# A change to a kernel

A Trainium2 kernel in raw Bass. Each change is traced through the code before it is run; then its result is given, and at the end why.

## The inputs

The reference program's inputs, by name, type and shape:

~~~text
r_dense_x: float32 [2048, 128]
ids: int32 [2048, 26]
tbl_0: float32 [1250, 128]
tbl_1: float32 [125000, 128]
tbl_2: float32 [1000, 128]
tbl_3: float32 [1000, 128]
tbl_4: float32 [12500, 128]
tbl_5: float32 [1250, 128]
tbl_6: float32 [12500, 128]
tbl_7: float32 [12500, 128]
tbl_8: float32 [1250, 128]
tbl_9: float32 [1250, 128]
tbl_10: float32 [12500, 128]
tbl_11: float32 [12500, 128]
tbl_12: float32 [1250, 128]
tbl_13: float32 [12500, 128]
tbl_14: float32 [1000, 128]
tbl_15: float32 [1000, 128]
tbl_16: float32 [12500, 128]
tbl_17: float32 [1000, 128]
tbl_18: float32 [12500, 128]
tbl_19: float32 [1250, 128]
tbl_20: float32 [1250, 128]
tbl_21: float32 [1250, 128]
tbl_22: float32 [1000, 128]
tbl_23: float32 [1000, 128]
tbl_24: float32 [1250, 128]
tbl_25: float32 [1000, 128]
W_top1: float32 [479, 512]
b_top1: float32 [512]
W_top2: float32 [512, 256]
b_top2: float32 [256]
W_top3: float32 [256, 1]
~~~

## The kernel

This version passes the check below.

~~~python
from contextlib import ExitStack
import numpy as np
import concourse.bass as bass
from concourse import mybir
F32 = mybir.dt.float32
F32R = mybir.dt.float32r
I32 = mybir.dt.int32
ALU = mybir.AluOpType
ACT = mybir.ActivationFunctionType
P = 128
D = 128
TABLES = 26
F = TABLES + 1
HID1, HID2 = 512, 256
HALF = 2 * P
TILES, HALVES = 16, 8
VROWS, SPRAYED = 125, 112
CHUNKS = [8] * 8
KEPT = len(CHUNKS)
CHUNK_AT = [sum(CHUNKS[:n]) for n in range(KEPT + 1)]
UNIT = 2
UNITS = CHUNK_AT[KEPT] // UNIT
HOTS = 10
IDS = 3
PAIRS = (KEPT + 1) // 2
PAIR = [range(2 * p, min(2 * p + 2, KEPT)) for p in range(PAIRS)]
WHOLE_FIRST = 4
SPLIT_AT = {n: i for i, n in enumerate([*range(WHOLE_FIRST, KEPT), *range(WHOLE_FIRST)])}
SIZES = sorted(set(CHUNKS))
ROW_NO_AT = {n: sum(SIZES[:i]) for i, n in enumerate(SIZES)}
GATHERED = TABLES - KEPT
GROUPS = [range(f, min(f + 4, GATHERED)) for f in range(0, GATHERED, 4)]
TURNS = len(GROUPS)
ROWS = 14
FEATS = 2
FPAD = 32
FOUR = 3 * FPAD + F
BATCH = 8
BATCHES = 4
WIDTH = 3
RECTS = [(3, 5), (6, 8), (9, 11), (12, 14), (15, 18), (18, 20), (21, 24), (24, 26), (1, 2)]
RECT_AT = [sum(x[1] for x in RECTS[:n]) for n in range(len(RECTS))]
LAST_BY_SP, LAST_BY_ACT, LAST_BY_POOL = (0, 1, 2), (3, 4, 8), (5, 6, 7)
ZP_CHUNKS = 4
PACK = 16 * len(RECTS)
OUTS = 7
def feat_turns():
    order = [("ids", 0, n) for n in range(PAIRS)]
    for n in range(PAIRS):
        order += [("pair", 0, n), ("tile", 0, n)]
    order += [("tile", 0, PAIRS), ("ids", 1, 0), ("ids", 1, 1)]
    for t in range(1, TILES):
        h = t // 2
        if t % 2 == 0:
            order += [("tile", t, 0), ("pair", h, 2), ("tile", t, 1), ("ids", h + 1, 0), ("tile", t, 2),
                      ("ids", h + 1, 1), ("pair", h, 3), ("tile", t, 3), ("tile", t, 4)]
        elif h + 1 < HALVES:
            order += [("tile", t, 0), ("tile", t, 1), ("ids", h + 1, 2), ("tile", t, 2), ("pair", h + 1, 0),
                      ("tile", t, 3), ("ids", h + 1, 3), ("pair", h + 1, 1), ("tile", t, 4)]
        else:
            order += [("tile", t, n) for n in range(TURNS)]
    return {x: n for n, x in enumerate(x for x in order if x[0] == "tile" or x[1] < HALVES)}
FEAT_AT = feat_turns()
def units_before(h, n):
    return UNITS * h + CHUNK_AT[n] // UNIT
def row_at(t, f):
    return (GATHERED * t + f) % ROWS
def turns_before(t, f):
    x = GATHERED * t + f - ROWS
    return 0 if x < 0 else TURNS * (x // GATHERED) + x % GATHERED // 4 + 1
def bass_dlrm_tower(nc, dense_t, ids_gathered, ids_kept, gathered, kept, w1, b1, w2, b2, w3, out):
    with ExitStack() as ctx:
        def sb(name, shape, dt=F32):
            return ctx.enter_context(nc.sbuf_tensor(name, shape, dt))
        def lo(name, shape):
            at = (nc.sbuf_base + 31) // 32 * 32
            part = ctx.enter_context(nc.sbuf_tensor(name, shape, F32R, align_bytes=32))
            return part, nc.alloc_sbuf_tensor_at(f"{name}_before", shape, F32, offset=at)
        def pb(name, shape):
            return ctx.enter_context(nc.psum_tensor(name, shape, F32))
        def sem(name):
            return ctx.enter_context(nc.semaphore(name))
        ident, ident_r = sb("ident", [P, P]), sb("ident_r", [P, PAIRS], F32R)
        row_int, row_no = sb("row_int", [P, sum(SIZES)], I32), sb("row_no", [P, sum(SIZES)])
        table_hi = sb("table_hi", [VROWS, CHUNK_AT[KEPT], D], F32R)
        table_lo, table = lo("table_lo", [VROWS, CHUNK_AT[KEPT], D])
        ids_now = sb("ids_now", [P, TILES, GATHERED], I32)
        rows = sb("rows", [P, ROWS, D])
        ids_few = sb("ids_few", [PAIRS, 2, HALF], I32)
        ids_few_no = sb("ids_few_no", [P, 2, HALF], F32R)
        ids_all = sb("ids_all", [P, IDS, 2, HALF])
        hot = sb("hot", [P, HOTS, UNIT, HALF], F32R)
        dense = sb("dense", [P, HALF])
        feat = [sb(f"feat{i}", [P, P * FPAD]) for i in range(FEATS)]
        stage = sb("stage", [P, KEPT, P])
        z = sb("z", [P, TABLES, P])
        zp_hi = sb("zp_hi", [P, ZP_CHUNKS, HALF], F32R)
        zp_lo, zp = zip(*[lo(f"zp_lo{i}", [P, ZP_CHUNKS, HALF]) for i in range(2)])
        w1_hi = sb("w1_hi", [P, ZP_CHUNKS, HID1], F32R)
        w1_lo, w1_sb = lo("w1_lo", [P, ZP_CHUNKS, HID1])
        w2_hi = sb("w2_hi", [P, HID1 // P, HID2], F32R)
        w2_lo, w2_sb = lo("w2_lo", [P, HID1 // P, HID2])
        w3_sb = sb("w3_sb", [P, HID2 // P])
        b1_sb = sb("b1_sb", [P, HID1 // P])
        b2_sb = sb("b2_sb", [P, HID2 // P])
        hid1_hi = sb("hid1_hi", [P, HID1 // P, HALF], F32R)
        hid1_lo, hid1 = lo("hid1_lo", [P, HID1 // P, HALF])
        hid2 = sb("hid2", [P, HID2 // P, HALF])
        y = sb("y", [1, HALF])
        ps_feat = [pb(f"ps_feat{i}", [P, 512]) for i in range(2)]
        ps_gram = [pb(f"ps_gram{i}", [P, BATCH, P]) for i in range(2)]
        ps_mlp = [pb(f"ps_mlp{i}", [P, 512]) for i in range(2)]
        constants_set = sem("constants_set")
        ident_ready = sem("ident_ready")
        row_no_ready = sem("row_no_ready")
        pads_ready = sem("pads_ready")
        weights_landed = sem("weights_landed")
        biases_landed = sem("biases_landed")
        weights_hi, weights_split = sem("weights_hi"), sem("weights_split")
        table_landed = [sem(f"table_landed{n}") for n in range(KEPT)]
        hi_ready, lo_ready = sem("hi_ready"), sem("lo_ready")
        ids_landed = sem("ids_landed")
        rows_landed = [[sem(f"rows_landed{i}_{n}") for n in range(TURNS)] for i in range(2)]
        ids_few_landed, ids_few_ready = sem("ids_few_landed"), sem("ids_few_ready")
        ids_spread = sem("ids_spread")
        dense_landed, dense_put = sem("dense_landed"), sem("dense_put")
        hot_built, hot_free = sem("hot_built"), sem("hot_free")
        turned, emptied = sem("turned"), sem("emptied")
        unstaged = sem("unstaged")
        gram_done = sem("gram_done")
        z_by_act, z_by_dve = sem("z_by_act"), sem("z_by_dve")
        packed = [sem(f"packed{i}") for i in range(4)]
        packed_by_pool = sem("packed_by_pool")
        packed_dense = [sem(f"packed_dense{i}") for i in range(2)]
        zp_hi_ready, zp_lo_ready = sem("zp_hi_ready"), sem("zp_lo_ready")
        hid1_hi_ready, hid1_lo_ready = sem("hid1_hi_ready"), sem("hid1_lo_ready")
        mlp_done, mlp_copied = sem("mlp_done"), sem("mlp_copied")
        y_written = sem("y_written")
        last_gram = ps_gram[0][:].rearrange("p (i a) b -> p i (a b)", i=2)
        block = ctx.enter_context(nc.Block())
        def mlp_bank(at):
            n = at - OUTS * (HALVES - 1)
            return ps_feat[n] if n in (0, 1) else last_gram[:, n - 2, :] if n in (2, 3) else ps_mlp[at % 2]
        def feature(t, first, stop):
            return feat[t % FEATS][:].rearrange("d (c j f) -> d f j c", j=4, f=FPAD)[:, first:stop, :, :]
        def by_group(x):
            return x.rearrange("d f (j c) -> d f j c", j=4)
        def load_table(eng, n):
            x = kept[n].rearrange("(p c) d -> p (c d)", c=CHUNKS[n])
            for rows_of in (slice(0, SPRAYED), slice(SPRAYED, VROWS)):
                eng.dma_start(table[rows_of, CHUNK_AT[n]:CHUNK_AT[n + 1], :].rearrange("p c d -> p (c d)"),
                              x[rows_of, :]).then_inc(table_landed[n], 16)
        def pack_rects(eng, t, rects, done=None):
            h, q = t // 2, 32 * (t % 4)
            eng.wait_ge(z_by_act, BATCHES * (t + 1))
            eng.wait_ge(z_by_dve, BATCHES * (t + 1))
            for i in rects:
                (g, height), at = RECTS[i], RECT_AT[i]
                eng.dma_start(zp[h % 2][at:at + height, 0:WIDTH, P * (t % 2):P * (t % 2 + 1)],
                              z[q:q + height, g - 1:g - 1 + WIDTH, :]).then_inc(done or packed[t % 4], 16)
        @block.sync
        def _(sp):
            def load_ids(h):
                if h > 0:
                    sp.wait_ge(ids_few_ready, h)
                sp.dma_start(ids_few[:], ids_kept[:, h * HALF:(h + 1) * HALF].rearrange("(p k) s -> p k s", k=2)
                             ).then_inc(ids_few_landed, 16)
            def load_dense(h):
                if h > 0:
                    sp.wait_ge(dense_put, 2 * h)
                sp.dma_start(dense[:], dense_t[:, h * HALF:(h + 1) * HALF]).then_inc(dense_landed, 16)
            def pack(t):
                h = t // 2
                if t % 2 == 0:
                    if h >= 2:
                        sp.wait_ge(mlp_done, OUTS * (h - 2) + HID1 // P)
                    sp.dma_start(zp[h % 2][:, ZP_CHUNKS - 1, :], dense_t[:, h * HALF:(h + 1) * HALF]
                                 ).then_inc(packed_dense[h % 2], 16)
                pack_rects(sp, t, range(len(RECTS)) if t < TILES - 1 else LAST_BY_SP)
            load_ids(0)
            for n in range(KEPT):
                load_table(sp, n)
            load_dense(0)
            load_ids(1)
            sp.dma_start(w1_sb[:], w1).then_inc(weights_landed, 16)
            sp.dma_start(w2_sb[:], w2.rearrange("(k p) m -> p k m", p=P)).then_inc(weights_landed, 16)
            sp.dma_start(w3_sb[:], w3).then_inc(biases_landed, 16)
            sp.dma_start(b1_sb[:], b1).then_inc(biases_landed, 16)
            sp.dma_start(b2_sb[:], b2).then_inc(biases_landed, 16)
            load_dense(1)
            for t in range(2, TILES + 2):
                h = t // 2
                more = h + 1 < HALVES
                if t % 2 == 0 and more:
                    load_ids(h + 1)
                pack(t - 2)
                if t % 2 == 1 and more:
                    load_dense(h + 1)
        @block.gpsimd
        def _(pool):
            for n in SIZES:
                nc.gpsimd.iota(row_int[:, ROW_NO_AT[n]:ROW_NO_AT[n] + n], [[1, n]], base=0, channel_multiplier=n
                               ).then_inc(row_no_ready, 1)
            pool.wait_ge(constants_set, 1)
            nc.gpsimd.affine_select(out=ident[:], in_=ident[:], compare_op=ALU.not_equal, fill=1.0, base=0,
                                    pattern=[[-1, P]], channel_multiplier=1).then_inc(ident_ready, 1)
            pool.wait_ge(ids_landed, 16)
            for t in range(TILES):
                for n, group in enumerate(GROUPS):
                    if turns_before(t, group.stop - 1) > 0:
                        pool.wait_ge(turned, turns_before(t, group.stop - 1))
                    for f in group:
                        nc.gpsimd.indirect_dma_start(
                            rows[:, row_at(t, f), :], None, gathered[f],
                            bass.IndirectOffsetOnAxis(ap=ids_now[:, t, f:f + 1], axis=0),
                        ).then_inc(rows_landed[t % 2][n], 16)
            pack_rects(pool, TILES - 1, LAST_BY_POOL, packed_by_pool)
        @block.tensor
        def _(pe):
            def bank_free(at):
                if at >= 2:
                    pe.wait_ge(emptied, at - 1)
            def turn(t, n):
                at = FEAT_AT["tile", t, n]
                pe.wait_ge(rows_landed[t % 2][n], 16 * len(GROUPS[n]) * (t // 2 + 1))
                bank_free(at)
                for k, f in enumerate(GROUPS[n]):
                    mm = nc.tensor.transpose(ps_feat[at % 2][:, k * P:(k + 1) * P], rows[:, row_at(t, f), :], ident[:])
                mm.then_inc(turned, 1)
            def spread_ids(h, p):
                if h >= HALVES:
                    return
                at = FEAT_AT["ids", h, p]
                if p == 0:
                    pe.wait_ge(ids_few_ready, h + 1)
                bank_free(at)
                nc.tensor.matmul(ps_feat[at % 2][:], ident_r[:, p:p + 1].broadcast_to([P, P]),
                                 ids_few_no[:].rearrange("p k s -> p (k s)"), start=True, stop=True).then_inc(ids_spread, 1)
            def look_up(h, p):
                if h >= HALVES:
                    return
                at = FEAT_AT["pair", h, p]
                bank_free(at)
                for k, n in enumerate(PAIR[p]):
                    result = ps_feat[at % 2][:, k * HALF:(k + 1) * HALF]
                    whole = h == 0 and n < WHOLE_FIRST
                    if whole:
                        pe.wait_ge(table_landed[n], 16 * 2)
                    elif h <= 1:
                        pe.wait_ge(lo_ready, SPLIT_AT[n] + 1)
                    for i in range(CHUNKS[n] // UNIT):
                        u = units_before(h, n) + i
                        pe.wait_ge(hot_built, u + 1)
                        for c in range(UNIT):
                            ch = UNIT * i + c
                            first, last = ch == 0, ch == CHUNKS[n] - 1
                            columns = hot[0:VROWS, u % HOTS, c, :]
                            if whole:
                                mm = nc.tensor.matmul(result, table[:, CHUNK_AT[n] + ch, :], columns.bitcast(F32),
                                                      start=first, stop=last)
                            else:
                                nc.tensor.matmul(result, table_hi[:, CHUNK_AT[n] + ch, :], columns,
                                                 start=first, stop=False)
                                mm = nc.tensor.matmul(result, table_lo[:, CHUNK_AT[n] + ch, :], columns,
                                                      start=False, stop=last)
                        mm.then_inc(hot_free, 1)
            def products(t, b):
                x = feat[t % FEATS]
                if b == 0:
                    pe.wait_ge(emptied, max(FEAT_AT["tile", t, TURNS - 1], FEAT_AT["pair", t // 2, PAIRS - 1]) + 1)
                    pe.wait_ge(dense_put, t + 1)
                    if t % 2 == 1:
                        pe.wait_ge(unstaged, t // 2 + 1)
                    if t < FEATS:
                        pe.wait_ge(pads_ready, FEATS)
                at = BATCHES * t + b
                if at >= 2:
                    pe.wait_ge(z_by_act, at - 1)
                    pe.wait_ge(z_by_dve, at - 1)
                for c in range(BATCH):
                    four = x[:, P * (BATCH * b + c):P * (BATCH * b + c + 1)]
                    mm = nc.tensor.matmul(ps_gram[at % 2][0:FOUR, c, 0:4 * F], four[:, 0:FOUR],
                                          four.rearrange("d (j f) -> d j f", f=FPAD)[:, :, 0:F], start=True, stop=True)
                mm.then_inc(gram_done, 1)
            def split_matmuls(at, w_hi, w_lo, x_hi, x_lo, n):
                if at >= 2:
                    pe.wait_ge(mlp_copied, at - 1)
                for c in range(ZP_CHUNKS):
                    for k, (w, x) in enumerate([(w_hi, x_hi), (w_hi, x_lo), (w_lo, x_hi)]):
                        mm = nc.tensor.matmul(ps_mlp[at % 2][:, 0:HALF], w[:, c, n * P:(n + 1) * P], x[:, c, :],
                                              start=(c == 0 and k == 0), stop=(c == ZP_CHUNKS - 1 and k == 2))
                mm.then_inc(mlp_done, 1)
            def three(at, w_hi, w_lo, x_hi, x_lo, n, c, first, last):
                for k, (w, x) in enumerate([(w_hi, x_hi), (w_hi, x_lo), (w_lo, x_hi)]):
                    mm = nc.tensor.matmul(mlp_bank(at)[:, 0:HALF], w[:, c, n * P:(n + 1) * P], x[:, c, :],
                                          start=(first and k == 0), stop=(last and k == 2))
                return mm
            def last_layer1_dense():
                h = HALVES - 1
                pe.wait_ge(zp_lo_ready, h + 1)
                pe.wait_ge(emptied, len(FEAT_AT))
                for n in range(HID1 // P):
                    if n == 2:
                        pe.wait_ge(z_by_act, BATCHES * TILES - 1)
                        pe.wait_ge(z_by_dve, BATCHES * TILES - 1)
                    three(OUTS * h + n, w1_hi, w1_lo, zp_hi, zp_lo[h % 2], n, ZP_CHUNKS - 1, True, False)
            def last_layer1():
                h = HALVES - 1
                pe.wait_ge(zp_hi_ready, h + 3)
                for n in range(HID1 // P):
                    result, columns = mlp_bank(OUTS * h + n)[:, 0:HALF], slice(n * P, (n + 1) * P)
                    for c in range(ZP_CHUNKS - 1):
                        for w in (w1_hi, w1_lo):
                            nc.tensor.matmul(result, w[:, c, columns], zp_hi[:, c, :], start=False, stop=False)
                    if n == 0:
                        pe.wait_ge(zp_lo_ready, h + 3)
                    for c in range(ZP_CHUNKS - 1):
                        mm = nc.tensor.matmul(result, w1_hi[:, c, columns], zp_lo[h % 2][:, c, :],
                                              start=False, stop=c == ZP_CHUNKS - 2)
                    mm.then_inc(mlp_done, 1)
            def last_layer2():
                h = HALVES - 1
                at = OUTS * h + HID1 // P
                for c in range(HID1 // P):
                    pe.wait_ge(hid1_lo_ready, HID1 // P * h + c + 1)
                    if c == 0:
                        pe.wait_ge(mlp_copied, OUTS * h)
                    for n in range(HID2 // P):
                        mm = three(at + n, w2_hi, w2_lo, hid1_hi, hid1_lo, n, c, c == 0, c == HID1 // P - 1)
                        if c == HID1 // P - 1:
                            mm.then_inc(mlp_done, 1)
            def layer1(h, n):
                if h < 0:
                    return
                if n == 0:
                    pe.wait_ge(zp_lo_ready, h + 1)
                    if h == 0:
                        pe.wait_ge(weights_split, 1)
                split_matmuls(OUTS * h + n, w1_hi, w1_lo, zp_hi, zp_lo[h % 2], n)
            def layer2(h, n):
                if h < 0:
                    return
                if n == 0:
                    pe.wait_ge(hid1_lo_ready, HID1 // P * (h + 1))
                    if h == 0:
                        pe.wait_ge(weights_split, 2)
                split_matmuls(OUTS * h + HID1 // P + n, w2_hi, w2_lo, hid1_hi, hid1_lo, n)
            def layer3(h):
                if h < 0:
                    return
                if h == 0:
                    pe.wait_ge(biases_landed, 16 * 3)
                at = OUTS * h + OUTS - 1
                pe.wait_ge(mlp_copied, at)
                for c in range(HID2 // P):
                    mm = nc.tensor.matmul(mlp_bank(at)[0:1, 0:HALF], w3_sb[:, c:c + 1], hid2[:, c, :],
                                          start=(c == 0), stop=(c == HID2 // P - 1))
                mm.then_inc(mlp_done, 1)
            def even(t):
                h = t // 2
                products(t - 1, 0)
                turn(t, 0)
                products(t - 1, 1)
                look_up(h, 2)
                turn(t, 1)
                products(t - 1, 2)
                spread_ids(h + 1, 0)
                turn(t, 2)
                products(t - 1, 3)
                spread_ids(h + 1, 1)
                look_up(h, 3)
                turn(t, 3)
                layer2(h - 2, 0)
                turn(t, 4)
                layer2(h - 2, 1)
            def odd(t):
                h = t // 2
                products(t - 1, 0)
                turn(t, 0)
                products(t - 1, 1)
                layer3(h - 2)
                products(t - 1, 2)
                turn(t, 1)
                spread_ids(h + 1, 2)
                products(t - 1, 3)
                layer1(h - 1, 0)
                turn(t, 2)
                look_up(h + 1, 0)
                layer1(h - 1, 1)
                turn(t, 3)
                spread_ids(h + 1, 3)
                layer1(h - 1, 2)
                look_up(h + 1, 1)
                turn(t, 4)
                layer1(h - 1, 3)
            def last_odd(t):
                h = t // 2
                products(t - 1, 0)
                turn(t, 0)
                products(t - 1, 1)
                layer3(h - 2)
                products(t - 1, 2)
                turn(t, 1)
                products(t - 1, 3)
                layer1(h - 1, 0)
                turn(t, 2)
                for n in range(1, HID1 // P):
                    layer1(h - 1, n)
                turn(t, 3)
                turn(t, 4)
            pe.wait_ge(ident_ready, 2)
            for p in range(PAIRS):
                spread_ids(0, p)
            for n in range(PAIRS):
                look_up(0, n)
                turn(0, n)
            turn(0, PAIRS)
            spread_ids(1, 0)
            spread_ids(1, 1)
            odd(1)
            for t in range(2, TILES - 2, 2):
                even(t)
                odd(t + 1)
            even(TILES - 2)
            last_odd(TILES - 1)
            for b in range(BATCHES):
                products(TILES - 1, b)
            last_layer1_dense()
            layer2(HALVES - 2, 0)
            layer2(HALVES - 2, 1)
            layer3(HALVES - 2)
            last_layer1()
            last_layer2()
            layer3(HALVES - 1)
        def copy_products(eng, copy, js, done, t, b):
            at = BATCHES * t + b
            eng.wait_ge(gram_done, at + 1)
            if t >= 4 and b == 0:
                eng.wait_ge(packed[t % 4], PACK * (t // 4))
            q = 32 * (t % 4)
            for j in js:
                op = copy(z[q:q + F, :, 32 * j + BATCH * b:32 * j + BATCH * (b + 1)],
                          ps_gram[at % 2][32 * j:32 * j + F, :, F * j + 1:F * (j + 1)].rearrange("p c g -> p g c"))
            op.then_inc(done, 1)
        @block.scalar
        def _(act):
            copy = nc.scalar.copy
            def empty_turn(t, n):
                at = FEAT_AT["tile", t, n]
                act.wait_ge(turned, TURNS * t + n + 1)
                if t >= FEATS and n == 0:
                    act.wait_ge(gram_done, BATCHES * (t - FEATS + 1))
                group = GROUPS[n]
                copy(feature(t, group.start, group.stop),
                     by_group(ps_feat[at % 2][:, 0:P * len(group)].rearrange("d (f s) -> d f s", s=P))
                     ).then_inc(emptied, 1)
            def empty_pair(h, p):
                if h >= HALVES:
                    return
                at = FEAT_AT["pair", h, p]
                first, stop = PAIR[p].start, PAIR[p].stop
                act.wait_ge(hot_free, units_before(h, stop))
                found = ps_feat[at % 2][:, 0:HALF * len(PAIR[p])].rearrange("d (f s) -> d f s", s=HALF)
                if p == 0 and h >= 1:
                    act.wait_ge(gram_done, BATCHES * (2 * h - 1))
                copy(feature(2 * h, GATHERED + first, GATHERED + stop), by_group(found[:, :, 0:P]))
                if p == 0 and h >= 1:
                    act.wait_ge(unstaged, h)
                copy(stage[:, first:stop, :], found[:, :, P:HALF]).then_inc(emptied, 1)
            def number_ids(h):
                if h >= HALVES:
                    return
                if h == 0:
                    act.wait_ge(constants_set, 2)
                act.wait_ge(ids_few_landed, 16 * (h + 1))
                if h > 0:
                    act.wait_ge(ids_spread, PAIRS * h)
                copy(ids_few_no[0:PAIRS, :, :], ids_few[:]).then_inc(ids_few_ready, 1)
            def empty_ids(h, p):
                if h >= HALVES:
                    return
                at, no = FEAT_AT["ids", h, p], PAIRS * h + p
                act.wait_ge(ids_spread, no + 1)
                if no >= IDS:
                    old = no - IDS
                    act.wait_ge(hot_built, units_before(old // PAIRS, PAIR[old % PAIRS].stop))
                copy(ids_all[:, no % IDS, :, :].rearrange("p k s -> p (k s)"), ps_feat[at % 2][:]).then_inc(emptied, 1)
            def unstage(t):
                act.wait_ge(emptied, FEAT_AT["pair", t // 2, PAIRS - 1] + 1)
                if t >= FEATS:
                    act.wait_ge(gram_done, BATCHES * (t - FEATS + 1))
                copy(feature(t, GATHERED, TABLES), by_group(stage[:])).then_inc(unstaged, 1)
            def take(t, b):
                copy_products(act, copy, (2, 3), z_by_act, t, b)
            def zp_packed(t):
                by_pool = 16 * len(LAST_BY_POOL) if t == TILES - 1 else 0
                act.wait_ge(packed[t % 4], PACK * (t // 4 + 1) - by_pool)
                if by_pool > 0:
                    act.wait_ge(packed_by_pool, by_pool)
            def split_zp(h, chunks=slice(0, ZP_CHUNKS), samples=slice(0, HALF)):
                copy(zp_hi[:, chunks, samples], zp[h % 2][:, chunks, samples]).then_inc(zp_hi_ready, 1)
            def split_half(h):
                if h < 0:
                    return
                if h >= 1:
                    act.wait_ge(mlp_done, OUTS * (h - 1) + HID1 // P)
                zp_packed(2 * h)
                zp_packed(2 * h + 1)
                act.wait_ge(packed_dense[h % 2], 16 * (h // 2 + 1))
                split_zp(h)
            def result1(h, n):
                if h < 0:
                    return
                at = OUTS * h + n
                if n == 0 and h == 0:
                    act.wait_ge(biases_landed, 16 * 3)
                act.wait_ge(mlp_done, at + 1)
                nc.scalar.activation(hid1[:, n, :], mlp_bank(at)[:, 0:HALF], ACT.Relu,
                                     bias=b1_sb[:, n:n + 1]).then_inc(mlp_copied, 1)
                act.wait_ge(mlp_copied, at + 1)
                copy(hid1_hi[:, n, :], hid1[:, n, :]).then_inc(hid1_hi_ready, 1)
            def result2(h, n):
                if h < 0:
                    return
                at = OUTS * h + HID1 // P + n
                act.wait_ge(mlp_done, at + 1)
                nc.scalar.activation(hid2[:, n, :], mlp_bank(at)[:, 0:HALF], ACT.Relu,
                                     bias=b2_sb[:, n:n + 1]).then_inc(mlp_copied, 1)
            def store_y(h):
                if h < 0:
                    return
                at = OUTS * h + OUTS - 1
                act.wait_ge(mlp_done, at + 1)
                if h > 0:
                    act.wait_ge(y_written, 16 * h)
                copy(y[:], mlp_bank(at)[0:1, 0:HALF]).then_inc(mlp_copied, 1)
                act.wait_ge(mlp_copied, at + 1)
                act.dma_start(out[h * HALF:(h + 1) * HALF, :].rearrange("b o -> o b"), y[:]).then_inc(y_written, 16)
            def even(t):
                h = t // 2
                take(t - 1, 0)
                empty_turn(t, 0)
                take(t - 1, 1)
                number_ids(h + 1)
                empty_pair(h, 2)
                empty_turn(t, 1)
                take(t - 1, 2)
                empty_ids(h + 1, 0)
                empty_turn(t, 2)
                take(t - 1, 3)
                empty_ids(h + 1, 1)
                empty_pair(h, 3)
                empty_turn(t, 3)
                result2(h - 2, 0)
                empty_turn(t, 4)
                result2(h - 2, 1)
            def odd(t):
                h = t // 2
                take(t - 1, 0)
                empty_turn(t, 0)
                take(t - 1, 1)
                store_y(h - 2)
                split_half(h - 1)
                take(t - 1, 2)
                empty_turn(t, 1)
                empty_ids(h + 1, 2)
                take(t - 1, 3)
                unstage(t)
                result1(h - 1, 0)
                empty_turn(t, 2)
                empty_pair(h + 1, 0)
                result1(h - 1, 1)
                empty_turn(t, 3)
                empty_ids(h + 1, 3)
                result1(h - 1, 2)
                empty_pair(h + 1, 1)
                empty_turn(t, 4)
                result1(h - 1, 3)
            def last_odd(t):
                h = t // 2
                take(t - 1, 0)
                empty_turn(t, 0)
                take(t - 1, 1)
                store_y(h - 2)
                split_half(h - 1)
                take(t - 1, 2)
                empty_turn(t, 1)
                take(t - 1, 3)
                unstage(t)
                result1(h - 1, 0)
                empty_turn(t, 2)
                for n in range(1, HID1 // P):
                    result1(h - 1, n)
                empty_turn(t, 3)
                empty_turn(t, 4)
            def split_table(n):
                act.wait_ge(table_landed[n], 16 * 2)
                chunks = slice(CHUNK_AT[n], CHUNK_AT[n + 1])
                copy(table_hi[:, chunks, :], table[:, chunks, :]).then_inc(hi_ready, 1)
            act.dma_start(ids_now[:].rearrange("p t f -> p (t f)"), ids_gathered).then_inc(ids_landed, 16)
            act.wait_ge(row_no_ready, len(SIZES))
            copy(row_no[:], row_int[:]).then_inc(row_no_ready, 1)
            number_ids(0)
            for p in range(PAIRS):
                empty_ids(0, p)
            empty_pair(0, 0)
            empty_turn(0, 0)
            for n in (4, 5, 6):
                split_table(n)
            empty_pair(0, 1)
            empty_turn(0, 1)
            for n in (7, 0, 1):
                split_table(n)
            empty_pair(0, 2)
            empty_turn(0, 2)
            number_ids(1)
            for n in (2, 3):
                split_table(n)
            empty_pair(0, 3)
            empty_turn(0, 3)
            empty_turn(0, 4)
            empty_ids(1, 0)
            empty_ids(1, 1)
            odd(1)
            act.wait_ge(weights_landed, 16 * 2)
            copy(w1_hi[:], w1_sb[:]).then_inc(weights_hi, 1)
            for t in range(2, TILES - 2, 2):
                even(t)
                odd(t + 1)
                if t == 2:
                    copy(w2_hi[:], w2_sb[:]).then_inc(weights_hi, 1)
            even(TILES - 2)
            last_odd(TILES - 1)
            h = HALVES - 1
            act.wait_ge(packed_dense[h % 2], 16 * (h // 2 + 1))
            split_zp(h, slice(ZP_CHUNKS - 1, ZP_CHUNKS))
            for b in range(BATCHES):
                take(TILES - 1, b)
            pack_rects(act, TILES - 1, LAST_BY_ACT)
            zp_packed(TILES - 2)
            split_zp(h, slice(0, ZP_CHUNKS - 1), slice(0, P))
            zp_packed(TILES - 1)
            split_zp(h, slice(0, ZP_CHUNKS - 1), slice(P, HALF))
            store_y(h - 1)
            for n in range(HID1 // P):
                result1(h, n)
            result2(h, 0)
            result2(h, 1)
            store_y(h)
            act.wait_ge(y_written, 16 * HALVES)
        @block.vector
        def _(dve):
            copy = nc.vector.tensor_copy
            def rest(lo, x, hi):
                return nc.vector.tensor_tensor(lo, x, hi.bitcast(F32), ALU.subtract)
            def build(h, p):
                if h >= HALVES:
                    return
                dve.wait_ge(emptied, FEAT_AT["ids", h, p] + 1)
                ids = ids_all[:, (PAIRS * h + p) % IDS, :, :]
                for k, n in enumerate(PAIR[p]):
                    no = ROW_NO_AT[CHUNKS[n]]
                    for i in range(CHUNKS[n] // UNIT):
                        u = units_before(h, n) + i
                        if u >= HOTS:
                            dve.wait_ge(hot_free, u - HOTS + 1)
                        for c in range(UNIT):
                            op = nc.vector.tensor_scalar(hot[0:VROWS, u % HOTS, c, :], ids[0:VROWS, k, :],
                                                         row_no[0:VROWS, no + UNIT * i + c:no + UNIT * i + c + 1], None,
                                                         ALU.is_equal)
                        op.then_inc(hot_built, 1)
            def put_dense(t):
                dve.wait_ge(dense_landed, 16 * (t // 2 + 1))
                if t >= FEATS:
                    dve.wait_ge(gram_done, BATCHES * (t - FEATS + 1))
                copy(feature(t, TABLES, F)[:, 0, :, :],
                     dense[:, P * (t % 2):P * (t % 2 + 1)].rearrange("d (j c) -> d j c", j=4)).then_inc(dense_put, 1)
            def take(t, b):
                copy_products(dve, copy, (0, 1), z_by_dve, t, b)
            def rest_zp(h, part=0, chunks=slice(0, ZP_CHUNKS), samples=slice(0, HALF)):
                if h < 0:
                    return
                dve.wait_ge(zp_hi_ready, h + part + 1)
                rest(zp_lo[h % 2][:, chunks, samples], zp[h % 2][:, chunks, samples], zp_hi[:, chunks, samples]
                     ).then_inc(zp_lo_ready, 1)
            def rest_hid1(h, n):
                if h < 0:
                    return
                dve.wait_ge(hid1_hi_ready, HID1 // P * h + n + 1)
                rest(hid1_lo[:, n, :], hid1[:, n, :], hid1_hi[:, n, :]).then_inc(hid1_lo_ready, 1)
            def even(t):
                h = t // 2
                take(t - 1, 0)
                rest_hid1(h - 2, 3)
                take(t - 1, 1)
                build(h, 3)
                take(t - 1, 2)
                put_dense(t)
                take(t - 1, 3)
                build(h + 1, 0)
            def odd(t):
                h = t // 2
                take(t - 1, 0)
                take(t - 1, 1)
                rest_zp(h - 1)
                take(t - 1, 2)
                put_dense(t)
                take(t - 1, 3)
                build(h + 1, 1)
                rest_hid1(h - 1, 0)
                rest_hid1(h - 1, 1)
                build(h + 1, 2)
                rest_hid1(h - 1, 2)
            def last_odd(t):
                h = t // 2
                take(t - 1, 0)
                take(t - 1, 1)
                rest_zp(h - 1)
                take(t - 1, 2)
                put_dense(t)
                take(t - 1, 3)
                for n in range(HID1 // P):
                    rest_hid1(h - 1, n)
            def split_table(n):
                dve.wait_ge(hi_ready, SPLIT_AT[n] + 1)
                if n < WHOLE_FIRST:
                    dve.wait_ge(hot_free, units_before(0, n + 1))
                chunks = slice(CHUNK_AT[n], CHUNK_AT[n + 1])
                rest(table_lo[:, chunks, :], table[:, chunks, :], table_hi[:, chunks, :]).then_inc(lo_ready, 1)
            nc.vector.memset(ident[:], 0.0).then_inc(constants_set, 1)
            nc.vector.memset(ids_few_no[:].bitcast(F32), 0.0).then_inc(constants_set, 1)
            for i in range(FEATS):
                nc.vector.memset(feat[i][:].rearrange("d (s f) -> d s f", f=FPAD)[:, :, F:FPAD], 0.0
                                 ).then_inc(pads_ready, 1)
            dve.wait_ge(ident_ready, 1)
            copy(ident_r[:], ident[:, 0:PAIRS]).then_inc(ident_ready, 1)
            dve.wait_ge(row_no_ready, len(SIZES) + 1)
            build(0, 0)
            build(0, 1)
            build(0, 2)
            for n in range(WHOLE_FIRST, KEPT):
                split_table(n)
            put_dense(0)
            build(0, 3)
            split_table(0)
            split_table(1)
            take(0, 0)
            split_table(2)
            take(0, 1)
            build(1, 0)
            split_table(3)
            take(0, 2)
            take(0, 3)
            put_dense(1)
            build(1, 1)
            build(1, 2)
            dve.wait_ge(weights_hi, 1)
            rest(w1_lo[:], w1_sb[:], w1_hi[:]).then_inc(weights_split, 1)
            for t in range(2, TILES - 2, 2):
                even(t)
                odd(t + 1)
                if t == 2:
                    dve.wait_ge(weights_hi, 2)
                    rest(w2_lo[:], w2_sb[:], w2_hi[:]).then_inc(weights_split, 1)
            even(TILES - 2)
            last_odd(TILES - 1)
            h = HALVES - 1
            rest_zp(h, 0, slice(ZP_CHUNKS - 1, ZP_CHUNKS))
            for b in range(BATCHES):
                take(TILES - 1, b)
            for n in range(HID2 // P):
                at = OUTS * (h - 1) + HID1 // P + n
                dve.wait_ge(mlp_done, at + 1)
                nc.vector.tensor_scalar(hid2[:, n, :], mlp_bank(at)[:, 0:HALF], b2_sb[:, n:n + 1], 0.0, ALU.add, ALU.max
                                        ).then_inc(mlp_copied, 1)
            rest_zp(h, 1, slice(0, ZP_CHUNKS - 1), slice(0, P))
            rest_zp(h, 2, slice(0, ZP_CHUNKS - 1), slice(P, HALF))
            for n in range(HID1 // P):
                rest_hid1(h, n)
def lay_out_w1(w1, order):
    w = np.zeros((P, ZP_CHUNKS, w1.shape[1]), w1.dtype)
    i, j = np.triu_indices(F, k=1)
    row = np.full((F, F), -1)
    row[i, j] = row[j, i] = np.arange(len(i))
    done = set()
    for (first, height), at in zip(RECTS, RECT_AT):
        for c in range(WIDTH):
            g = first + c
            if g in done:
                continue
            done.add(g)
            n = min(g, height)
            w[at:at + n, c] = w1[row[order[:n], order[g]]]
    w[:, ZP_CHUNKS - 1] = w1[len(i):]
    return w
def kernel(**inputs):
    import concourse.bacc as bacc
    from concourse.bass_utils import run_bass_kernel_spmd
    x = {k: np.asarray(v) for k, v in inputs.items()}
    tables = [x[f"tbl_{f}"] for f in range(TABLES)]
    kept = sorted(range(TABLES), key=lambda f: len(tables[f]))[:KEPT]
    gathered = [f for f in range(TABLES) if f not in kept]
    order = np.array(gathered + kept + [TABLES])
    arrays = {"in_dense_t": np.ascontiguousarray(x["r_dense_x"].T)}
    arrays["in_ids_gathered"] = np.ascontiguousarray(
        x["ids"][:, gathered].reshape(TILES, P, GATHERED).transpose(1, 0, 2).reshape(P, TILES * GATHERED))
    arrays["in_ids_kept"] = np.ascontiguousarray(x["ids"][:, kept].T)
    for f in range(TABLES):
        arrays[f"in_tbl_{f}"] = tables[f]
    arrays["in_w1"] = lay_out_w1(x["W_top1"], order)
    arrays["in_b1"] = np.ascontiguousarray(x["b_top1"].reshape(-1, P).T)
    arrays["in_w2"] = x["W_top2"]
    arrays["in_b2"] = np.ascontiguousarray(x["b_top2"].reshape(-1, P).T)
    arrays["in_w3"] = np.ascontiguousarray(x["W_top3"].reshape(-1, P).T)
    nc = bacc.Bacc("TRN2", target_bir_lowering=False, num_devices=1)
    aps = {k: nc.dram_tensor(k, a.shape, mybir.dt.from_np(a.dtype), kind="ExternalInput").ap()
           for k, a in arrays.items()}
    out = nc.dram_tensor("out_y", (x["ids"].shape[0], 1), F32, kind="ExternalOutput").ap()
    bass_dlrm_tower(nc, aps["in_dense_t"], aps["in_ids_gathered"], aps["in_ids_kept"],
                    [aps[f"in_tbl_{f}"] for f in gathered], [aps[f"in_tbl_{f}"] for f in kept],
                    aps["in_w1"], aps["in_b1"], aps["in_w2"], aps["in_b2"], aps["in_w3"], out)
    r = run_bass_kernel_spmd(nc, [arrays], core_ids=[0])
    return r.results[0]["out_y"]
~~~

## The check

Each version is built for the chip and then run in the instruction-level simulator with its race detector on. The run must end, and the outputs must be finite and agree with the reference within bounds. A version can fail by a data race, a semaphore race, a deadlock, NaN or inf, wrong values, a read of memory that it has not written, or a refusal by the build. The simulator fills memory that was never written with NaN and refuses most reads of bytes that still belong to an earlier tile.

## Change 1, to the kernel above

~~~diff
--- before.py
+++ after.py
@@ -44,6 +44,7 @@
 ZP_CHUNKS = 4
 PACK = 16 * len(RECTS)
 OUTS = 7
+FEAT_BANKS = 3
 def feat_turns():
     order = [("ids", 0, n) for n in range(PAIRS)]
     for n in range(PAIRS):
@@ -107,9 +108,9 @@
         hid1_lo, hid1 = lo("hid1_lo", [P, HID1 // P, HALF])
         hid2 = sb("hid2", [P, HID2 // P, HALF])
         y = sb("y", [1, HALF])
-        ps_feat = [pb(f"ps_feat{i}", [P, 512]) for i in range(2)]
+        ps_feat = [pb(f"ps_feat{i}", [P, 512]) for i in range(FEAT_BANKS)]
         ps_gram = [pb(f"ps_gram{i}", [P, BATCH, P]) for i in range(2)]
-        ps_mlp = [pb(f"ps_mlp{i}", [P, 512]) for i in range(2)]
+        ps_mlp = pb("ps_mlp", [P, 2, HALF])
         constants_set = sem("constants_set")
         ident_ready = sem("ident_ready")
         row_no_ready = sem("row_no_ready")
@@ -140,7 +141,13 @@
         block = ctx.enter_context(nc.Block())
         def mlp_bank(at):
             n = at - OUTS * (HALVES - 1)
-            return ps_feat[n] if n in (0, 1) else last_gram[:, n - 2, :] if n in (2, 3) else ps_mlp[at % 2]
+            if n in (0, 1):
+                return ps_feat[n]
+            if n in (2, 3):
+                return last_gram[:, n - 2, :]
+            if n == HID1 // P + 1:
+                return ps_feat[2]
+            return ps_mlp[:, at % 2, :]
         def feature(t, first, stop):
             return feat[t % FEATS][:].rearrange("d (c j f) -> d f j c", j=4, f=FPAD)[:, first:stop, :, :]
         def by_group(x):
@@ -218,14 +225,14 @@
         @block.tensor
         def _(pe):
             def bank_free(at):
-                if at >= 2:
-                    pe.wait_ge(emptied, at - 1)
+                if at >= FEAT_BANKS:
+                    pe.wait_ge(emptied, at - FEAT_BANKS + 1)
             def turn(t, n):
                 at = FEAT_AT["tile", t, n]
                 pe.wait_ge(rows_landed[t % 2][n], 16 * len(GROUPS[n]) * (t // 2 + 1))
                 bank_free(at)
                 for k, f in enumerate(GROUPS[n]):
-                    mm = nc.tensor.transpose(ps_feat[at % 2][:, k * P:(k + 1) * P], rows[:, row_at(t, f), :], ident[:])
+                    mm = nc.tensor.transpose(ps_feat[at % FEAT_BANKS][:, k * P:(k + 1) * P], rows[:, row_at(t, f), :], ident[:])
                 mm.then_inc(turned, 1)
             def spread_ids(h, p):
                 if h >= HALVES:
@@ -234,7 +241,7 @@
                 if p == 0:
                     pe.wait_ge(ids_few_ready, h + 1)
                 bank_free(at)
-                nc.tensor.matmul(ps_feat[at % 2][:], ident_r[:, p:p + 1].broadcast_to([P, P]),
+                nc.tensor.matmul(ps_feat[at % FEAT_BANKS][:], ident_r[:, p:p + 1].broadcast_to([P, P]),
                                  ids_few_no[:].rearrange("p k s -> p (k s)"), start=True, stop=True).then_inc(ids_spread, 1)
             def look_up(h, p):
                 if h >= HALVES:
@@ -242,7 +249,7 @@
                 at = FEAT_AT["pair", h, p]
                 bank_free(at)
                 for k, n in enumerate(PAIR[p]):
-                    result = ps_feat[at % 2][:, k * HALF:(k + 1) * HALF]
+                    result = ps_feat[at % FEAT_BANKS][:, k * HALF:(k + 1) * HALF]
                     whole = h == 0 and n < WHOLE_FIRST
                     if whole:
                         pe.wait_ge(table_landed[n], 16 * 2)
@@ -287,7 +294,7 @@
                     pe.wait_ge(mlp_copied, at - 1)
                 for c in range(ZP_CHUNKS):
                     for k, (w, x) in enumerate([(w_hi, x_hi), (w_hi, x_lo), (w_lo, x_hi)]):
-                        mm = nc.tensor.matmul(ps_mlp[at % 2][:, 0:HALF], w[:, c, n * P:(n + 1) * P], x[:, c, :],
+                        mm = nc.tensor.matmul(mlp_bank(at)[:, 0:HALF], w[:, c, n * P:(n + 1) * P], x[:, c, :],
                                               start=(c == 0 and k == 0), stop=(c == ZP_CHUNKS - 1 and k == 2))
                 mm.then_inc(mlp_done, 1)
             def three(at, w_hi, w_lo, x_hi, x_lo, n, c, first, last):
@@ -452,7 +459,7 @@
                     act.wait_ge(gram_done, BATCHES * (t - FEATS + 1))
                 group = GROUPS[n]
                 copy(feature(t, group.start, group.stop),
-                     by_group(ps_feat[at % 2][:, 0:P * len(group)].rearrange("d (f s) -> d f s", s=P))
+                     by_group(ps_feat[at % FEAT_BANKS][:, 0:P * len(group)].rearrange("d (f s) -> d f s", s=P))
                      ).then_inc(emptied, 1)
             def empty_pair(h, p):
                 if h >= HALVES:
@@ -460,7 +467,7 @@
                 at = FEAT_AT["pair", h, p]
                 first, stop = PAIR[p].start, PAIR[p].stop
                 act.wait_ge(hot_free, units_before(h, stop))
-                found = ps_feat[at % 2][:, 0:HALF * len(PAIR[p])].rearrange("d (f s) -> d f s", s=HALF)
+                found = ps_feat[at % FEAT_BANKS][:, 0:HALF * len(PAIR[p])].rearrange("d (f s) -> d f s", s=HALF)
                 if p == 0 and h >= 1:
                     act.wait_ge(gram_done, BATCHES * (2 * h - 1))
                 copy(feature(2 * h, GATHERED + first, GATHERED + stop), by_group(found[:, :, 0:P]))
@@ -484,7 +491,7 @@
                 if no >= IDS:
                     old = no - IDS
                     act.wait_ge(hot_built, units_before(old // PAIRS, PAIR[old % PAIRS].stop))
-                copy(ids_all[:, no % IDS, :, :].rearrange("p k s -> p (k s)"), ps_feat[at % 2][:]).then_inc(emptied, 1)
+                copy(ids_all[:, no % IDS, :, :].rearrange("p k s -> p (k s)"), ps_feat[at % FEAT_BANKS][:]).then_inc(emptied, 1)
             def unstage(t):
                 act.wait_ge(emptied, FEAT_AT["pair", t // 2, PAIRS - 1] + 1)
                 if t >= FEATS:
~~~

### Trace

1. The diff, in order.
 - `FEAT_BANKS = 3` is added.
 - `ps_feat` grows from 2 to 3 tiles of [P, 512] fp32. `ps_mlp` changes from two [P, 512] tiles to one [P, 2, HALF] tile.
 - `mlp_bank`: within the last half, n = 0, 1 stay on `ps_feat[n]` and 2, 3 on `last_gram`; n = 5 now takes `ps_feat[2]`; all else takes `ps_mlp[:, at % 2, :]`.
 - `bank_free` waits for `emptied >= at - 2` once `at >= 3`.
 - `turn`, `spread_ids`, `look_up`, `empty_turn`, `empty_pair` and `empty_ids` index `ps_feat` by `at % FEAT_BANKS`.
 - `split_matmuls` writes `mlp_bank(at)[:, 0:HALF]`. Its wait on `mlp_copied` is unchanged.

2. PSUM space. `ps_feat`: 3 × 2 KiB. `ps_gram`: two tiles of 8 × 128 × 4 = 4096 bytes, or 4 banks. `ps_mlp`: 2 × 256 × 4 = 2048 bytes, 1 bank. The total is 3 + 4 + 1 = 8 banks, exactly the 16 KiB per partition. It fits, with each `ps_feat` tile one bank and both MLP halves in one bank.

3. The three-bank rotation. Does `emptied >= at - 2` cover the old tenant? Turns at = 0, 1, 2 take banks 0, 1, 2 with no wait. at = 3 uses bank 0 and waits for `emptied >= 1`, so turn 0 is emptied. at = 10 uses bank 1 and waits for 8, so turns 0..7 are emptied, including 7 in bank 1. For the last turn L, L - 3 is emptied. ScalarE alone raises `emptied`, once per entry, in `FEAT_AT` order: in `odd` the order is tile 0, tile 1, ids 2, tile 2, pair 0, tile 3, ids 3, pair 1, tile 4 on both engines. The rotation closes.

4. Does anything else rely on the tighter wait? `rows` reuse goes through `turned`, `ids_few_no` through `ids_spread`, `ids_all` through `hot_built`, and `feat` through `gram_done` and the `emptied` wait in `products`. None counts on two banks. A weaker wait adds no deadlock edge. Closed.

5. Shapes. `mlp_bank(at)[:, 0:HALF]` on `ps_mlp[:, at % 2, :]` gives [128, 256]. `layer3` takes `[0:1, 0:HALF]`, which is legal. Every reader (`result1`, `result2`, `store_y`, the VectorE `hid2` loop) also goes through `mlp_bank`, so no old `ps_mlp` indexing remains.

6. The last half, h = 7, with at from 49. n = 0..3 use `ps_feat[0]`, `ps_feat[1]` and two banks of `ps_gram[0]`; `pe.wait_ge(emptied, len(FEAT_AT))` frees all `ps_feat` tiles. `last_layer2` interleaves n = 4 (at 53, `ps_mlp` half 1) and n = 5 (`ps_feat[2]`). Two groups open together therefore sit in separate banks, and a `start` on one does not clear the other's bits. `layer3` at 55 waits for `mlp_copied >= 55`, so at 53 and 54 have been read. This part closes.

7. Now the other halves: two results share the `ps_mlp` bank. `split_matmuls` has `if at >= 2: pe.wait_ge(mlp_copied, at - 1)`. For h = 0, n = 1, at = 1 there is no wait. For n = 2, at = 2 it waits for `mlp_copied >= 1`, so result 0 has been read and result 1 need not have been. Group 2 then writes half 0 while ScalarE's `nc.scalar.activation(hid1[:, n, :], mlp_bank(at)[:, 0:HALF], ...)` reads half 1. Both halves cover all 128 partitions of one bank. In the earlier code at = 1 and at = 2 were different banks, so this wait was enough.

8. Does byte disjointness excuse it? The Trainium skill's PSUM page says that a TensorE write and a ScalarE or VectorE read of one bank and quadrant at once is a collision even at disjoint columns, and must be guarded by bank, not address. The halves are disjoint columns, same quadrants, so disjointness does not help.

9. Could another wait order them? In `odd(3)`, TensorE runs `layer1(0, 0)`, `turn(3, 2)`, `look_up(2, 0)`, `layer1(0, 1)`. Let a be the index of tile (3, 0). `turn(3, 2)` is a + 3 and waits until a is emptied; `look_up` is a + 4 and waits until a + 1 is emptied. ScalarE runs `empty_ids` (a + 2), then `result1(0, 0)`, then `empty_turn(3, 2)` (a + 3). So both waits can be met before `result1(0, 0)`. The lookup's `hot_built` comes from VectorE's `build(2, 0)`, placed in `even(2)`, before any `rest_hid1`; it waits on `emptied` for ids (2, 0), which ScalarE empties in its own `even(2)`, before `result1(0, 0)`, and its refills wait on `hot_free` from TensorE. Nothing orders the read of at = 0 before the write of at = 1.

10. A middle and a late trip. In `last_odd(15)`, `for n in range(1, HID1 // P): layer1(h - 1, n)` runs groups 43, 44, 45 back to back. Group 44 waits for `mlp_copied >= 43`, that is, 42 read. Result 43 can be read only after `mlp_done >= 44`, raised by the last matmul of group 43, just as TensorE moves to 44. With 12 matmuls of 256 columns in group 44, the activation reads in the same bank at the same time. Later, `layer2(HALVES - 2, 0)` and `(…, 1)` are 46 and 47: 47 waits for 46 results, while VectorE's `hid2` loop reads 46.

11. Do accumulated values suffer otherwise? Group at ends with `stop` before group at + 1 starts, so a clear of the bank's written bits by the next `start` touches no open sum, and the skill says that it clears bits, not data. No wrong accumulation follows from this alone.

12. Weighing. Space, rotation, shapes and the last half hold. The MLP bank is unguarded between consecutive results: no wait separates the read of at from the write of at + 1, first for at 0 and 1, and the back-to-back groups overlap on ordinary timing. The forecast is a PSUM bank conflict reported as a data race.

Verdict before the run: it fails with a data race (chance of passing: 7 in 100).

### Result

The version failed with a data race.

~~~text
PsumBankConflict: PSUM bank conflict (core 0): PE WRITE(ps_mlp) and the earlier Activation READ(ps_mlp) both use PSUM bank 7, partitions 0-31, and nothing orders them: the earlier instruction is Activation instruction #86 and engine PE is only synchronized with Activation instructions through #81.
Prior Instruction I-4580 : ACT Activation wait:S[mlp_done]>=1 out=[dt.float32@hid1_lo_before_54_set:[[1024, 128], [1, 256]]] in=[dt.float32@ps_mlp_set:[[512, 128], [1, 256]], dt.float32@b1_sb_set:[[4, 128], [1, 1]], 1, 0] func=ActivationFunctionType.Relu  update:S[mlp_copied]++1
Current Instruction I-1866 :  PE Matmult out=[dt.float32@ps_mlp_set+256:[[512, 128], [1, 256]]] in=[dt.float32r@zp_hi_set:[[1024, 128], [1, 256]], dt.float32r@w1_hi_set+128:[[2048, 128], [1, 128]]] start_tensor_calc=True stop_tensor_calc=False tile_size=(128, 128) tile_position=(0, 0) 
~~~

## Trying a fix

Steps 7 and 9 found it: `I-4580` (`mlp_done` >= 1) reads result 0, and `I-1866` at `+256` starts result 1, both in bank 7. The wait in `split_matmuls` must require `mlp_copied` >= `at`, from `at = 1`, covering both engines' reads and step 10's groups.

~~~diff
--- before.py
+++ after.py
@@ -291,6 +291,6 @@
                 mm.then_inc(gram_done, 1)
             def split_matmuls(at, w_hi, w_lo, x_hi, x_lo, n):
-                if at >= 2:
-                    pe.wait_ge(mlp_copied, at - 1)
+                if at >= 1:
+                    pe.wait_ge(mlp_copied, at)
                 for c in range(ZP_CHUNKS):
                     for k, (w, x) in enumerate([(w_hi, x_hi), (w_hi, x_lo), (w_lo, x_hi)]):
~~~

Every `split_matmuls` group now starts after the previous result is read; `layer3` already waits for `at`, and `last_layer2` for 49. The risk is a deadlock, yet each `result1`, `result2` or VectorE `hid2` read needs only TensorE work placed before the next group, in `even`, `odd`, `last_odd` and the tail. PSUM stays at eight banks. A second conflict hidden behind the first is the remaining doubt, and a small one. Chance of passing: 92 in 100.

The patched version passed the check.

The run confirms that the tightened wait removes the conflict and adds no deadlock in the simulator; the patched version was not run on a chip. The patch cures the fault and keeps three `ps_feat` banks and the shared `ps_mlp` bank. It gives up the overlap of a group's matmuls with the read of the preceding result inside layer 1 or layer 2. The first group of a layer was already ordered.

## Why change 1 failed

The deciding rule, in the message and the Trainium skill's PSUM page, guards by bank and quadrant, not address. Before the change, `ps_mlp[at % 2]` alternated banks, so a wait that left the preceding result unread was enough. By that page an overlap on a chip raises `PSUM_COLLISION` and mostly gives the reader wrong data. Overlap is likely where groups 43 to 45 run back to back; not run on a chip.

The trace in hindsight. Steps 7 to 9 hold and decided it: the unchanged wait, the collision at disjoint columns, and the check that neither `turn(3, 2)` nor `look_up(2, 0)` orders the read before the write. Step 12 overstates when it says that no wait separates the read of at from the write of at + 1: `layer3` waits for `mlp_copied >= at`, the first group of `layer2` waits through `hid1_lo_ready`, and the first group of `layer1` waits through `zp_lo_ready`, which follows `store_y` on ScalarE. The unguarded pairs are those inside layer 1 and inside layer 2. The failing run reached this conflict after a successful build, and the patched version passes with three `ps_feat` banks, so the runs bear out the eight-bank sum of step 2 and the rotation of steps 3 and 4. The simultaneous access in step 10 is a timing estimate that no run shows.

To carry over. When two rotating PSUM results are packed into one bank on the same quadrants, recount each producer wait: a wait that leaves the preceding result unread was safe across two banks, but lets a matmul write beside that read in one.
